# A change to a kernel

A Trainium2 kernel in raw Bass. Each change is traced through the code before it is run; then its result is given, and at the end why.

## The inputs

From the reference program:

~~~python
kernel_name = 'mk_seq_postln_d2_jaxref_r8_61ea13'
~~~

The reference program's inputs, by name, type and shape:

~~~text
L0_attn_x: float32 [1, 2048, 128]
L0_attn_Wq: float32 [128, 128]
L0_attn_bq: float32 [128]
L0_attn_Wk: float32 [128, 32]
L0_attn_bk: float32 [32]
L0_attn_Wv: float32 [128, 32]
L0_attn_bv: float32 [32]
L0_attn_Wo: float32 [128, 128]
L0_attn_bo: float32 [128]
L0_ffn_w1: float32 [128, 512]
L0_ffn_b1: float32 [512]
L0_ffn_w2: float32 [512, 128]
L0_ffn_b2: float32 [128]
L1_attn_Wq: float32 [128, 128]
L1_attn_Wk: float32 [128, 128]
L1_attn_Wv: float32 [128, 128]
L1_attn_Wo: float32 [128, 128]
L1_attn_bo: float32 [128]
L1_ffn_w1_w: float32 [512, 128]
L1_ffn_w1_s: float32 [512]
L1_ffn_w2_w: float32 [512, 128]
L1_ffn_w2_s: float32 [512]
L1_ffn_h1_w: float32 [512, 512]
L1_ffn_h1_s: float32 [512]
L1_ffn_h2_w: float32 [512, 512]
L1_ffn_h2_s: float32 [512]
L1_ffn_w3_w: float32 [128, 512]
L1_ffn_w3_s: float32 [128]
~~~

## The kernel

This version passes the check below. Parts that the changes do not touch are left out, as marked.

~~~python
from contextlib import ExitStack
import concourse.bass as bass
from concourse import mybir
F32 = mybir.dt.float32
BF16 = mybir.dt.bfloat16
ALU = mybir.AluOpType
ACT = mybir.ActivationFunctionType
AX_X = mybir.AxisListType.X
T = 2048
D = 128
H = 16
HD = D // H
P = 128
CH = 512
NC = T // CH
TPC = CH // P
NT = T // P
QUADS = H // 4
HID = 512
KH = HID // P
ROWS = 64
MROW = 6 * HD
Q_PARTS = (0, 0, 1, 0, 2, 1)
K_PARTS = (0, 1, 0, 2, 0, 1)
SCALE = float(HD) ** -0.5
EPS = 1e-5
FIRST = ["Wq", "Wqs", "Wk", "Wks", "Wv", "ident"]
FIRST_W = [D, D, D, D, D, P]
VEC = ["bq", "bqs", "bk", "bks"]
MASKS = ["mask_ts", "mask_st"]
REST = ["Wo", "W1", "W2", "Wq1", "Wk1", "Wv1", "Wo1", "A", "B", "H1", "H2", "W3"]
REST_W = [D, HID, KH * D, D, D, D, D, HID, HID, KH * HID, KH * HID, KH * D]
COLS = ["b1", "sa", "sb", "s1", "s2"]
def offsets():
    at, off = 0, {}
    for n, w in list(zip(FIRST, FIRST_W)) + [(n, 1) for n in VEC]:
        off[n] = (at, w)
        at += w
    first = at
    for n in MASKS:
        off[n] = (at, P)
        at += P
    for n, w in list(zip(REST, REST_W)) + [(n, KH) for n in COLS]:
        off[n] = (at, w)
        at += w
    return off, first, first + P * len(MASKS), at
OFF, FIRST_END, MASKS_END, PACK_W = offsets()
ROWV = ["bv", "bo", "b2", "bo1", "s3"]
def steps_of(c):
    full = [[(tile, 0, 0)] for tile in range(TPC * c)]
    diag = [[(TPC * c, 0, 0)], [(TPC * c + 1, P, 0), (TPC * c + 3, 3 * P, 3 * P)], [(TPC * c + 2, 2 * P, 0)]]
    return full + (diag[::-1] if c else diag)
STEPS = [(c, tiles) for c in range(NC) for tiles in steps_of(c)]
NSTEP = len(STEPS)
STEP0 = [min(u for u in range(NSTEP) if STEPS[u][0] == c) for c in range(NC)]
LAST = [u for u in range(NSTEP) if u + 1 == NSTEP or STEPS[u + 1][0] != STEPS[u][0]]
WIDTH = [sum(CH - t0 for _, t0, _ in tiles) for _, tiles in STEPS]
LAG = 2
SLOTS = 4
RING = 3
def blocks_of(c):
    full = [(i, j, 1, k, CH) for k in range(c) for i in range(TPC) for j in range(4)]
    return full + [(i, j, n, c, (i + 1) * P) for i, n in ((0, 4), (1, 2), (2, 1), (3, 1)) for j in range(0, 4, n)]
BLOCKS = [(c, *block) for c in range(NC) for block in blocks_of(c)]
NMAX = len(BLOCKS)
MAX_END = [max(b for b in range(NMAX) if BLOCKS[b][0] == c) + 1 for c in range(NC)]
TURN = STEP0[3] - 2
def blocks_done():
    cost = [n * width + P // 2 for _, _, _, n, _, width in BLOCKS]
    share = [sum(cost[:n]) / sum(cost) for n in range(NMAX + 1)]
    done = []
    for u in range(NSTEP + 1):
        passed = WIDTH[TURN:u] if u > TURN else WIDTH[TURN:] + WIDTH[:u]
        part = sum(passed) / sum(WIDTH)
        done.append(max(n for n in range(NMAX + 1) if share[n] <= part + 1e-9))
    return done
DONE = blocks_done()
ROWS_AT = {min(u for u in range(TURN + 1, NSTEP) if DONE[u] >= MAX_END[0]): (1, 0),
           max(STEP0[3] + 1, min(u for u in range(TURN + 1, NSTEP) if DONE[u] >= MAX_END[1])): (1, 1),
           STEP0[2] - 2: (0, 2), TURN: (0, 3)}
CUT = STEP0[2] + TPC
def start_done():
    ends = [(0, MAX_END[1] - 12), (1, MAX_END[1]), (STEP0[2] - 2, MAX_END[2]), (CUT, DONE[CUT])]
    return [a + (b - a) * (u - u0) // (u1 - u0) for (u0, a), (u1, b) in zip(ends, ends[1:]) for u in range(u0, u1)] + \
        [DONE[CUT]]
START_DONE = start_done()
START_ROWS_AT = {1: (0, 1), STEP0[2] - 2: (0, 2)}
OUT_STEP = TURN + 1
EARLY = TPC * (NC - 1)
MLP1 = [("gate", 0), ("gate", 1), ("turn", 3), ("h1", 0), ("h1", 1), ("h2", 0), ("h2", 1), ("out", 0), ("gate", 2),
        ("out", 1), ("gate", 3), ("h1", 2), ("h1", 3), ("h2", 2), ("h2", 3), ("out", 2), ("out", 3)]
def mlp1_index(kind, c):
    before = MLP1[:MLP1.index((kind, c))]
    return KH * NC + KH * len([k for k, _ in before if k not in ("out", "turn")])
def program(nc, x_in, xT_in, pack, rows, cos, sin, out):
    with ExitStack() as ctx:
        def sb(name, shape, dt=F32):
            return ctx.enter_context(nc.sbuf_tensor(name, shape, dt))
        def psum(name, shape):
            return ctx.enter_context(nc.psum_tensor(name, shape, F32))
        def sem(name):
            return ctx.enter_context(nc.semaphore(name))
        q_all = nc.dram_tensor("q_all", (H, ROWS, T), BF16).ap()
        k_all = nc.dram_tensor("k_all", (H, ROWS, T), BF16).ap()
        q_quad = q_all.rearrange("(g a h) r t -> g (h r) a t", g=QUADS, a=2)
        k_quad = k_all.rearrange("(g a h) r t -> g (h r) a t", g=QUADS, a=2)
        W = sb("W", [P, PACK_W])
        R = sb("R", [P, len(ROWV), D])
        X = sb("X", [P, NT, D])
        XB = sb("XB", [P, NT, D])
        XT = sb("XT", [P, T])
        ident16 = sb("ident16", [P, P], BF16)
        mask_ts = sb("mask_ts", [P, P], BF16)
        mask_st = sb("mask_st", [P, P], BF16)
        Qn = sb("Qn", [P, 2, 3 * CH], BF16)
        Kn = sb("Kn", [P, 2, 2, 3 * CH], BF16)
        Qr = sb("Qr", [P, 2, CH], BF16)
        Kr = sb("Kr", [P, 2, 2, T], BF16)
        V = sb("V", [P, NT, H, HD])
        Vq = sb("Vq", [P, NT, 4, 32])
        work = sb("work", [P, 8 * 1024])
        probs = work[:, :].rearrange("p (s j n) -> p s j n", s=SLOTS, j=4)
        hid = work[:, :].rearrange("p (s k n) -> p s k n", s=4, k=KH)
        O = sb("O", [P, QUADS, T])
        flat = O[:, :, :].rearrange("p g t -> p (g t)")
        uq, uk, rq, rk = (flat[:, 2 * k * CH:2 * (k + 1) * CH].rearrange("p (s n) -> p s n", s=2) for k in (0, 1, 3, 4))
        tq, tk = flat[:, 4 * CH:5 * CH], flat[:, 5 * CH:6 * CH]
        angles = work[:, 2 * T:4 * T].rearrange("p (f n) -> p f n", f=2)
        parts16 = flat[:, 10 * CH:16 * CH].bitcast(BF16).rearrange("p (s k n) -> p s k n", s=4, k=3)
        q_parts = [parts16[:, s] for s in (0, 1)]
        k_parts = [parts16[:, s] for s in (2, 3)]
        fill = work[:, 0:2 * T].bitcast(BF16).rearrange("p (f n) -> p f n", f=2)
        maxp = sb("maxp", [P, 2, 16, NC])
        mx = sb("mx", [P, 2, 16])
        mres = sb("mres", [P, 2, 16])
        nmax = sb("nmax", [P, 2, 16, 3], BF16)
        mrow = sb("mrow", [12, 2, CH], BF16)
        rden = sb("rden", [P, 2, H])
        attn = sb("attn", [P, 2, D])
        attnT = sb("attnT", [P, 2, D])
        Y = sb("Y", [P, 2, TPC, D])
        stats = sb("stats", [P, 2, TPC, 6])
        mean_var = sb("mean_var", [P, 2, TPC, 2])
        veps = sb("veps", [P, 2, TPC])
        rstd = sb("rstd", [P, 2, TPC])
        mhalf = sb("mhalf", [P, TPC])
        ST = psum("ST", [P, RING, 512])
        MX = psum("MX", [P, RING, 512])
        OT = psum("OT", [P, 512])
        MT = psum("MT", [P, 512])
        bank_of = [ST[:, 0, :], ST[:, 1, :], ST[:, 2, :], MX[:, 0, :], MX[:, 1, :], MX[:, 2, :], OT[:, :], MT[:, :]]
        half = [ST[:, 0, :], ST[:, 1, :], ST[:, 2, :], MX[:, 2, :]]
        def q_banks(L, c):
            return (half[2], None) if L else (bank_of[5 * c % 8], bank_of[(5 * c + 1) % 8])
        def k_banks(L, c):
            return (half[3], None) if L else (bank_of[(5 * c + 2) % 8], bank_of[(5 * c + 3) % 8])
        def v_bank(L, c):
            return MT[:, :] if L else bank_of[(5 * c + 4) % 8]
        def w(name, k=0, n=None):
            at, width = OFF[name]
            n = width if n is None else n
            return W[:, at + k * n:at + (k + 1) * n]
        def row(name):
            return R[:, ROWV.index(name), :]
        s_w1 = sem("s_w1")
        s_xin = sem("s_xin")
        s_masks = sem("s_masks")
        s_rest = sem("s_rest")
        s_rows = sem("s_rows")
        s_x = sem("s_x")
        s_ang = [sem("s_ang0"), sem("s_ang1")]
        s_cst = sem("s_cst")
        s_c16 = sem("s_c16")
        s_ones = sem("s_ones")
        s_proj = sem("s_proj")
        s_took = sem("s_took")
        s_rot = sem("s_rot")
        s_uq = sem("s_uq")
        s_uk = sem("s_uk")
        s_q1 = sem("s_q1")
        s_q2 = sem("s_q2")
        s_q3 = sem("s_q3")
        s_rq = sem("s_rq")
        s_k1 = sem("s_k1")
        s_k2 = sem("s_k2")
        s_k3 = sem("s_k3")
        s_rk = sem("s_rk")
        s_qst = [sem("s_qst0"), sem("s_qst1")]
        s_kst = [sem("s_kst0"), sem("s_kst1")]
        s_n = [sem(f"s_n{k}") for k in range(NC - 1)]
        s_kr = [sem(f"s_kr{k}") for k in range(NC)]
        s_qr = sem("s_qr")
        s_vq = sem("s_vq")
        s_max = sem("s_max")
        s_red = sem("s_red")
        s_comb = sem("s_comb")
        s_nmax = sem("s_nmax")
        s_mtp = sem("s_mtp")
        s_mrow = sem("s_mrow")
        s_mq = [sem("s_mq0"), sem("s_mq1")]
        s_st = sem("s_st")
# ... lines 202 to 207 left out
        s_atp = sem("s_atp")
        s_ate = sem("s_ate")
        s_wo = sem("s_wo")
        s_y = sem("s_y")
        s_yr = sem("s_yr")
        s_t3 = sem("s_t3")
        s_bn = sem("s_bn")
        s_mv = sem("s_mv")
        s_ve = sem("s_ve")
        s_rs = sem("s_rs")
        s_ln = sem("s_ln")
        s_xb = sem("s_xb")
        s_xtp = sem("s_xtp")
        s_xt = sem("s_xt")
        s_ha = sem("s_ha")
        s_hr = sem("s_hr")
        s_hb = sem("s_hb")
        s_hm = sem("s_hm")
        s_out = sem("s_out")
        block = ctx.enter_context(nc.Block())
        def q_src(c):
            return (Qn, c * CH) if c < NC - 1 else (Qr, 0)
        @block.sync
        def _(sp):
            sp.dma_start(W[:, 0:FIRST_END], pack[:, 0:FIRST_END]).then_inc(s_w1, 16)
            sp.dma_start(XT[:, 0:CH], xT_in[:, 0:CH]).then_inc(s_w1, 16)
            sp.dma_start(XT[:, CH:T], xT_in[:, CH:T]).then_inc(s_xin, 16)
            sp.wait_ge(s_cst, 2)
            for f, dst in enumerate((q_all, k_all)):
                sp.dma_start(dst[:, MROW:ROWS, :], fill[:, f, :]).then_inc(s_ones, 16)
            def store_parts(L, c):
                n = NC * L + c
                for done, parts, which, dst, landed in ((s_q3, q_parts, Q_PARTS, q_all, s_qst),
                                                        (s_k3, k_parts, K_PARTS, k_all, s_kst)):
                    sp.wait_ge(done, n + 1)
                    for term, part in enumerate(which):
                        sp.dma_start(dst[:, HD * term:HD * (term + 1), c * CH:(c + 1) * CH],
                                     parts[n % 2][:, part, :]).then_inc(landed[n % 2], 16)
            def stored(L, c):
                for landed in (s_qst[c % 2], s_kst[c % 2]):
                    sp.wait_ge(landed, 16 * 6 * (NC // 2 * L + c // 2 + 1))
            def load_near(g, k):
                sp.dma_start(Qn[:, :, k * CH:(k + 1) * CH],
                             q_quad[bass.ds(g, 1), :, :, k * CH:(k + 1) * CH].rearrange("g p a t -> (g p) a t"))\
                  .then_inc(s_n[k], 16)
                load_keys(Kn, g, k, s_n[k])
            def load_keys(K, g, k, landed):
                for h in range(2):
                    p0 = ROWS * h
                    sp.dma_start(K[p0:p0 + ROWS, :, h, k * CH:(k + 1) * CH],
                                 k_quad[bass.ds(g, 1), p0:p0 + ROWS, :, k * CH:(k + 1) * CH]
                                 .rearrange("g p a t -> (g p) a t")).then_inc(landed, 16)
            def load_last_queries(g):
                sp.dma_start(Qr[:, :, :], q_quad[bass.ds(g, 1), :, :, T - CH:T].rearrange("g p a t -> (g p) a t"))\
                  .then_inc(s_qr, 16)
            def place_max(L, g, c):
                G = QUADS * L + g
                sp.wait_ge(s_mrow, NC * G + c + 1)
                dst, at = q_src(c)
                for j in range(4):
                    p0 = ROWS * (j % 2) + MROW
                    sp.dma_start(dst[p0:p0 + 3, j // 2, at:at + CH], mrow[3 * j:3 * j + 3, c % 2, :])\
                      .then_inc(s_mq[c % 2], 16)
            def passed(L, g, u):
                sp.wait_ge(s_st, 4 * (NSTEP * (QUADS * L + g) + u))
            def back(L, g, more):
                if more:
                    passed(L, g, STEP0[2] + TPC)
                    load_near(g + 1, 0)
                    passed(L, g, STEP0[2] + 2 * TPC)
                    load_near(g + 1, 1)
                place_max(L, g, 3)
                if more:
                    passed(L, g, STEP0[3])
                    load_near(g + 1, 2)
                    place_max(L, g + 1, 0)
                    place_max(L, g + 1, 1)
                    for k in range(NC - 1):
                        passed(L, g, STEP0[3] + TPC * (k + 1))
                        load_keys(Kr, g + 1, k, s_kr[k])
                    passed(L, g, NSTEP)
                    load_last_queries(g + 1)
                    load_keys(Kr, g + 1, 3, s_kr[3])
            for L in range(2):
                store_parts(L, 0)
                for k in range(NC - 1):
                    store_parts(L, k + 1)
                    if L == 0 and k == 0:
                        sp.wait_ge(s_ones, 32)
                    stored(L, k)
                    load_near(0, k)
                place_max(L, 0, 0)
                for k in range(NC - 1):
                    load_keys(Kr, 0, k, s_kr[k])
                stored(L, NC - 1)
                load_keys(Kr, 0, NC - 1, s_kr[NC - 1])
                load_last_queries(0)
                place_max(L, 0, 1)
                place_max(L, 0, 2)
                with sp.Fori(0, QUADS - 1) as g:
                    back(L, g, True)
                    place_max(L, g + 1, 2)
                back(L, QUADS - 1, False)
            o_view = out[0].rearrange("(n p) d -> p n d", p=P)
            for c in range(NC):
                sp.wait_ge(s_ln, 3 * NC + c + 1)
                sp.dma_start(o_view[:, TPC * c:TPC * (c + 1), :], X[:, TPC * c:TPC * (c + 1), :]).then_inc(s_out, 16)
            sp.wait_ge(s_out, 16 * NC)
        @block.gpsimd
        def _(pool):
            pool.memset(fill[:, 0, :], 0.0).then_inc(s_cst, 1)
            pool.memset(fill[:, 1, :], 1.0).then_inc(s_cst, 1)
            pool.memset(mhalf[:, :], -0.5).then_inc(s_cst, 1)
            pool.memset(Vq[:, :, :, :], 0.0).then_inc(s_cst, 1)
            pool.wait_ge(s_cst, 4)
            pool.memset(Vq[:, :, :, HD:HD + 1], 1.0).then_inc(s_cst, 1)
            for h in range(2):
                pool.wait_ge(s_cst, 5 + h)
                pool.memset(Kr[ROWS * (1 - h):ROWS * (2 - h), :, h, :], 0.0).then_inc(s_cst, 1)
            pool.wait_ge(s_cst, 7)
            def add_bias(phase, name, c):
                if phase:
                    pool.wait_ge(s_ln, NC * (phase - 1) + c + 1)
                pool.tensor_tensor(XB[:, TPC * c:TPC * (c + 1), :], X[:, TPC * c:TPC * (c + 1), :],
                                   row(name).unsqueeze(1).to_broadcast([P, TPC, D]), ALU.add).then_inc(s_xb, 1)
            def split_keys(L, c):
                n = NC * L + c
                pool.wait_ge(s_k1, n + 1)
                pool.wait_ge(s_uk, n + 1)
                pool.tensor_tensor(rk[:, n % 2], uk[:, n % 2], k_parts[n % 2][:, 0, :], ALU.subtract).then_inc(s_rk, 1)
                pool.wait_ge(s_k2, n + 1)
                pool.wait_ge(s_rk, n + 1)
                pool.tensor_tensor(k_parts[n % 2][:, 2, :], rk[:, n % 2], k_parts[n % 2][:, 1, :], ALU.subtract)\
                    .then_inc(s_k3, 1)
            def take_values(L, g, k):
                pool.tensor_copy(Vq[:, TPC * k:TPC * (k + 1), :, 0:HD],
                                 V[:, TPC * k:TPC * (k + 1), bass.ds(4 * g, 4), :]).then_inc(s_vq, 1)
            def attention(L):
                with pool.Fori(0, QUADS - 1) as g:
                    for k in range(NC):
                        pool.wait_ge(s_pv, NSTEP * (QUADS * L + g) + (STEP0[3] + TPC * (k + 1) if k < 3 else NSTEP))
                        take_values(L, g + 1, k)
            def powers(phase, c):
                n = NC * phase + c
                pool.wait_ge(s_mv, n + 1)
                pool.tensor_scalar(veps[:, n % 2, :], mean_var[:, n % 2, :, 1], EPS, None, ALU.add).then_inc(s_ve, 1)
                pool.wait_ge(s_ve, n + 1)
                pool.tensor_tensor(rstd[:, n % 2, :], veps[:, n % 2, :], mhalf[:, :], ALU.pow).then_inc(s_rs, 1)
            def first_values(L):
                for k in range(NC):
                    pool.wait_ge(s_took, NC * L + k + 1)
                    take_values(L, 0, k)
            for c in range(NC):
                split_keys(0, c)
            first_values(0)
            pool.wait_ge(s_x, 16)
            pool.wait_ge(s_rows, 16)
            for c in range(NC):
                add_bias(0, "bo", c)
            attention(0)
            for c in range(NC):
                powers(0, c)
                add_bias(1, "b2", c)
            for step in range(NC + 2):
                if step < NC:
                    powers(1, step)
                if step >= 2:
                    split_keys(1, step - 2)
            first_values(1)
            for c in range(NC):
                add_bias(2, "bo1", c)
            attention(1)
            for phase in (2, 3):
                for c in range(NC):
                    powers(phase, c)
        @block.tensor
        def _(pe):
            def project(L, c):
                n = NC * L + c
                xt = XT[:, c * CH:(c + 1) * CH]
                if L:
                    pe.wait_ge(s_xt, NC + c + 1)
                    pe.wait_ge(s_uq, n)
                elif c == 0:
                    pe.wait_ge(s_w1, 32)
                else:
                    if c == 1:
                        pe.wait_ge(s_xin, 16)
                    if c >= 2:
                        pe.wait_ge(s_uk, c - 1)
                plain, swapped = q_banks(L, c)
                mm = pe.matmul(plain, w("Wq1" if L else "Wq"), xt, start=True, stop=True)
                if L == 0:
                    mm = pe.matmul(swapped, w("Wqs"), xt, start=True, stop=True)
                mm.then_inc(s_proj, 1)
                if L:
                    pe.wait_ge(s_uk, n)
                elif c:
                    pe.wait_ge(s_uq, c)
                plain, swapped = k_banks(L, c)
                mm = pe.matmul(plain, w("Wk1" if L else "Wk"), xt, start=True, stop=True)
                if L == 0:
                    mm = pe.matmul(swapped, w("Wks"), xt, start=True, stop=True)
                mm.then_inc(s_proj, 1)
                if L:
                    pe.wait_ge(s_took, n)
                    if c == 0:
                        pe.wait_ge(s_yr, NC)
                for i in range(TPC):
                    mm = pe.matmul(v_bank(L, c)[:, i * P:(i + 1) * P], XT[:, c * CH + i * P:c * CH + (i + 1) * P],
                                   w("Wv1" if L else "Wv"), start=True, stop=True)
                mm.then_inc(s_proj, 1)
            def max_block(L, g, b):
                n = NMAX * (QUADS * L + g) + b
                c, i, j0, heads, k, width = BLOCKS[b]
                Q, at = q_src(c)
                K = Kr if c == NC - 1 else Kn
                if b == 0 or BLOCKS[b - 1][0] != c:
                    if c == NC - 1:
                        pe.wait_ge(s_qr, 16 * (QUADS * L + g + 1))
                    else:
                        pe.wait_ge(s_n[c], 48 * (QUADS * L + g + 1))
                if c == NC - 1 and BLOCKS[b - 1][4] != k or b == MAX_END[2]:
                    pe.wait_ge(s_kr[k], 32 * (QUADS * L + g + 1))
                if not (L == 0 and isinstance(g, int) and g == 0 and b < RING):
                    pe.wait_ge(s_red, n - 2 if b >= RING - 1 else n - 1)
                for h in range(heads):
                    j = j0 + h
                    dst = MX[:, b % RING, h * width:(h + 1) * width]
                    mm = pe.matmul(dst, Q[:, j // 2, at + i * P:at + (i + 1) * P],
                                   K[:, j // 2, j % 2, k * CH:k * CH + width], start=True, stop=k < c)
                    if k == c:
                        mm = pe.matmul(dst[:, i * P:(i + 1) * P], ident16[:, :], mask_ts[:, :], start=False, stop=True)
                mm.then_inc(s_max, 1)
            def max_rows(L, g, c):
                n = NC * (QUADS * L + g) + c
                pe.wait_ge(s_nmax, n + 1)
                pe.wait_ge(s_mrow, n)
                for i in range(TPC):
                    mm = pe.matmul(MT[0:12, i * P:(i + 1) * P],
                                   nmax[:, c % 2, 4 * i:4 * i + 4, :].rearrange("p j k -> p (j k)"), ident16[:, :],
                                   start=True, stop=True)
                mm.then_inc(s_mtp, 1)
            def scores(L, g, u, j):
                G = QUADS * L + g
                idx = 4 * (NSTEP * G + u) + j
                c, tiles = STEPS[u]
                Q, at = q_src(c)
                K = Kr if c == NC - 1 else Kn
# ... lines 457 to 468 left out
            def sums(L, g, u, new):
                G = QUADS * L + g
# ... lines 471 to 482 left out
            def step(L, g, u, more, new):
                done = START_DONE if new else DONE
                rows_at = START_ROWS_AT if new else ROWS_AT
                first = 0 if u == TURN else done[u]
                count = done[u + 1] - first
                ahead = 1 if u >= TURN else 0
                def max_blocks(part):
                    if more or not ahead:
                        for b in range(first + count * part // 4, first + count * (part + 1) // 4):
                            max_block(L, g + ahead, b)
                scores(L, g, u, 0)
# ... lines 494 to 508 left out
            def steps(L, g, first, end, more=True, new=False):
                for u in range(first, end):
                    step(L, g, u, more, new)
            def attention(L):
                for b in range(START_DONE[0]):
                    max_block(L, 0, b)
                    if b == MAX_END[0] + RING - 1:
                        max_rows(L, 0, 0)
                steps(L, 0, 0, CUT, new=True)
                with pe.Fori(0, QUADS - 1) as g:
                    steps(L, g, CUT, NSTEP)
                    steps(L, g + 1, 0, CUT)
                steps(L, QUADS - 1, CUT, NSTEP, more=False)
                for u in range(NSTEP - LAG, NSTEP):
                    sums(L, QUADS - 1, u, False)
            def turn_sums(L, tile):
                n = NT * L + tile
                if tile == 0:
                    pe.wait_ge(s_red, NMAX * QUADS * (L + 1))
                if tile % TPC == 0:
                    pe.wait_ge(s_oe, NC * (QUADS * L + QUADS - 1) + tile // TPC + 1)
                if n >= 2:
                    pe.wait_ge(s_attn, n - 1)
                for g in range(QUADS):
                    mm = pe.transpose(MX[:, n % 2, g * P:(g + 1) * P], O[:, g, tile * P:(tile + 1) * P], w("ident"))
                mm.then_inc(s_turn, 1)
            def turn_attention(L, tile):
                n = NT * L + tile
                pe.wait_ge(s_attn, n + 1)
                if n:
                    pe.wait_ge(s_ate, n)
                pe.transpose(MX[:, 2, 0:P], attn[:, n % 2, :], w("ident")).then_inc(s_atp, 1)
# ... lines 541 to 553 left out
            def out_stages(L, tile, end, first=0):
                for stage, t in ((turn_sums, tile), (turn_attention, tile - 1), (output_product, tile - 2)):
                    if first <= t < end:
                        stage(L, t)
            def last_tiles(L):
                for tile in range(EARLY, NT + 2):
                    out_stages(L, tile, NT, EARLY)
                    if tile == EARLY:
                        pe.wait_ge(s_exp, 4 * NSTEP * QUADS * (L + 1))
                    if tile - EARLY < NC - 1:
                        channels(2 * NC * L + tile - EARLY)
            def channels(ln):
                pe.wait_ge(s_ln, ln + 1)
                pe.wait_ge(s_xt, ln)
                c = ln % NC
                for i in range(TPC):
                    mm = pe.transpose(OT[:, i * P:(i + 1) * P], X[:, TPC * c + i, :], w("ident"))
                mm.then_inc(s_xtp, 1)
            def out_product(ln, slot, weight):
                c = ln % NC
                pe.wait_ge(s_yr, ln - 1)
                for i in range(TPC):
                    for k in range(KH):
                        mm = pe.matmul(MX[:, c % 2, i * P:(i + 1) * P], hid[:, slot, k, i * P:(i + 1) * P],
                                       w(weight, k, D), start=(k == 0), stop=(k == KH - 1))
                mm.then_inc(s_y, 1)
# ... lines 580 to 609 left out
                    at = mlp1_index(kind, c)
                    if kind == "gate":
                        pe.wait_ge(s_xt, 2 * NC + c + 1)
                    elif kind == "h1":
                        pe.wait_ge(s_hm, KH * (c + 1))
                    else:
                        pe.wait_ge(s_hr, mlp1_index("h1", c) + KH)
                    for m in range(KH):
                        n = at + m
                        pe.wait_ge(s_hr, n - 1)
                        if kind == "gate":
                            pe.matmul(half[n % 2], w("A", m, P), XT[:, c * CH:(c + 1) * CH], start=True, stop=True)\
                              .then_inc(s_ha, 1)
                            b = KH * c + m
                            if b >= 2:
                                pe.wait_ge(s_hm, b - 1)
                            pe.matmul(half[2 + b % 2], w("B", m, P), XT[:, c * CH:(c + 1) * CH], start=True, stop=True)\
                              .then_inc(s_hb, 1)
                        else:
                            slot = c % 2 if kind == "h1" else 2 + c % 2
                            weight = "H1" if kind == "h1" else "H2"
                            for k in range(KH):
                                mm = pe.matmul(half[n % 2], w(weight, k, HID)[:, m * P:(m + 1) * P], hid[:, slot, k, :],
                                               start=(k == 0), stop=(k == KH - 1))
                            mm.then_inc(s_ha, 1)
            for c in range(NC):
                project(0, c)
            pe.wait_ge(s_c16, 5)
            pe.wait_ge(s_cst, 7)
            for L in range(2):
                pe.wait_ge(s_uk, NC * (L + 1))
                pe.wait_ge(s_took, NC * (L + 1))
                attention(L)
                last_tiles(L)
                (mlp1 if L else mlp0_and_project)()
        @block.scalar
        def _(act):
            def split(L, c):
                n = NC * L + c
                which = ((uq, rq, q_parts, s_uq, s_rq, s_q1, s_q2, s_qst, SCALE),
                         (uk, rk, k_parts, s_uk, s_rk, s_k1, s_k2, s_kst, 1.0))
                for u, _, parts, ready, _, one, _, landed, scale in which:
                    act.wait_ge(ready, n + 1)
                    if n >= 2:
                        act.wait_ge(landed[n % 2], 96 * (n // 2))
                    act.activation(parts[n % 2][:, 0, :], u[:, n % 2], ACT.Copy, scale=scale).then_inc(one, 1)
                for _, r, parts, _, rest, _, two, _, _ in which:
                    act.wait_ge(rest, n + 1)
                    act.activation(parts[n % 2][:, 1, :], r[:, n % 2], ACT.Copy).then_inc(two, 1)
            def keep_rows(L, g, c):
                n = NC * (QUADS * L + g) + c
                act.wait_ge(s_mtp, n + 1)
                act.activation(mrow[:, c % 2, :], MT[0:12, :], ACT.Copy).then_inc(s_mrow, 1)
            def keep_sums(L, g, c):
                act.wait_ge(s_pv, NSTEP * (QUADS * L + g) + LAST[c] + 1)
                act.activation(O[:, bass.ds(g, 1), c * CH:(c + 1) * CH].rearrange("p g t -> p (g t)"), OT[:, :],
                               ACT.Copy).then_inc(s_oe, 1)
            def steps(L, g, first, end, more=True, new=False):
                G = QUADS * L + g
                rows_at = START_ROWS_AT if new else ROWS_AT
                for u in range(first, end):
                    c = STEPS[u][0]
                    for j in range(4):
                        if j == 2 and u == STEP0[c] + LAG - 1 and not (new and c == 0):
                            keep_sums(L, *((g, c - 1) if c else (g - 1, NC - 1)))
                        if j == 2 and u in rows_at and (more or not rows_at[u][0]):
                            keep_rows(L, g + rows_at[u][0], rows_at[u][1])
                        if j == 3 and not more and 0 <= u - OUT_STEP - 1 < EARLY:
                            keep_attention(L, u - OUT_STEP - 1)
                        act.wait_ge(s_st, 4 * (NSTEP * G + u) + j + 1)
                        if not (new and u < SLOTS):
                            act.wait_ge(s_pv, NSTEP * G + u - SLOTS + 1)
                        act.activation(probs[:, u % SLOTS, j, 0:WIDTH[u]], ST[:, (4 * u + j) % RING, 0:WIDTH[u]],
                                       ACT.Exp).then_inc(s_exp, 1)
            def keep_channels(ln):
                act.wait_ge(s_xtp, ln + 1)
                c = ln % NC
                act.activation(XT[:, c * CH:(c + 1) * CH], OT[:, :], ACT.Copy).then_inc(s_xt, 1)
            def keep_attention(L, tile):
                n = NT * L + tile
                act.wait_ge(s_atp, n + 1)
                if n >= 2:
                    act.wait_ge(s_wo, n - 1)
                act.activation(attnT[:, n % 2, :], MX[:, 2, 0:P], ACT.Copy).then_inc(s_ate, 1)
            def last_tiles(L):
                for tile in range(EARLY, NT):
                    if tile - EARLY < NC - 1:
                        keep_channels(2 * NC * L + tile - EARLY)
                    keep_attention(L, tile)
# ... lines 699 to 712 left out
            def mlp1():
                for kind, c in MLP1:
# ... lines 715 to 722 left out
                    for m in range(KH):
# ... lines 724 to 731 left out
                        else:
                            act.activation(hid[:, c % 2, m, :], half[n % 2], ACT.Gelu,
                                           scale=w("s2", m, 1)).then_inc(s_hr, 1)
            for f, table in enumerate((cos, sin)):
                act.dma_start(angles[:, f, 0:CH], table[:, 0:CH]).then_inc(s_ang[0], 16)
            act.dma_start(R[:, :, :].rearrange("p a b -> p (a b)"), rows.partition_broadcast(P)).then_inc(s_rows, 16)
            for f, table in enumerate((cos, sin)):
                act.dma_start(angles[:, f, CH:T], table[:, CH:T]).then_inc(s_ang[1], 16)
            act.dma_start(W[:, FIRST_END:MASKS_END], pack[:, FIRST_END:MASKS_END]).then_inc(s_masks, 16)
# ... lines 741 to 755 left out
        def _(dve):
            def project(L, c):
                n = NC * L + c
                if L == 0 and c < 2:
                    dve.wait_ge(s_ang[c], 32)
                for qk, (u, t, ready, name, banks) in enumerate(((uq, tq, s_uq, "bq", q_banks(L, c)),
                                                                 (uk, tk, s_uk, "bk", k_banks(L, c)))):
                    u = u[:, n % 2]
                    dve.wait_ge(s_proj, 3 * n + qk + 1)
                    if n >= 2:
                        dve.wait_ge(s_k3 if qk else s_q3, n - 1)
                    if L == 0:
                        dve.scalar_tensor_tensor(u, banks[0], w(name), angles[:, 0, c * CH:(c + 1) * CH], ALU.add,
                                                 ALU.mult)
                        dve.scalar_tensor_tensor(t, banks[1], w(name + "s"), angles[:, 1, c * CH:(c + 1) * CH],
                                                 ALU.add, ALU.mult).then_inc(s_rot, 1)
                        dve.wait_ge(s_rot, 2 * n + qk + 1)
                        dve.tensor_tensor(u, u, t, ALU.add).then_inc(ready, 1)
                    else:
                        dve.tensor_copy(u, banks[0]).then_inc(ready, 1)
                dve.wait_ge(s_proj, 3 * n + 3)
                dst = V[:, TPC * c:TPC * (c + 1), :, :].rearrange("p n h d -> p n (h d)")
                src = v_bank(L, c).rearrange("p (n e) -> p n e", n=TPC)
                if L == 0:
                    if c == 0:
                        dve.wait_ge(s_rows, 16)
                    dve.tensor_tensor(dst, src, row("bv").unsqueeze(1).to_broadcast([P, TPC, D]), ALU.add)\
                       .then_inc(s_took, 1)
                else:
                    dve.tensor_copy(dst, src).then_inc(s_took, 1)
                if c:
                    third_part(L, c - 1)
                dve.wait_ge(s_q1, n + 1)
                dve.wait_ge(s_uq, n + 1)
                dve.scalar_tensor_tensor(rq[:, n % 2], uq[:, n % 2], SCALE, q_parts[n % 2][:, 0, :], ALU.mult,
                                         ALU.subtract).then_inc(s_rq, 1)
            def third_part(L, c):
                n = NC * L + c
                dve.wait_ge(s_q2, n + 1)
                dve.wait_ge(s_rq, n + 1)
                dve.tensor_tensor(q_parts[n % 2][:, 2, :], rq[:, n % 2], q_parts[n % 2][:, 1, :], ALU.subtract)\
                   .then_inc(s_q3, 1)
            def max_chunk(L, g, c):
                G = QUADS * L + g
# ... lines 800 to 818 left out
            def branch(ln, product_done, count):
# ... lines 820 to 826 left out
                else:
                    dve.tensor_tensor(y, bank, row("s3").unsqueeze(1).to_broadcast([P, TPC, D]), ALU.mult)\
                       .then_inc(s_t3, 1)
                    dve.wait_ge(s_t3, c + 1)
# ... lines 831 to 839 left out
            def normalise(ln):
                c = ln % NC
                dve.wait_ge(s_rs, ln + 1)
                for i in range(TPC):
                    ins = dve.tensor_scalar(X[:, TPC * c + i, :], Y[:, ln % 2, i, :], mean_var[:, ln % 2, i, 0:1],
                                            rstd[:, ln % 2, i:i + 1], ALU.subtract, ALU.mult)
                ins.then_inc(s_ln, 1)
            def attention_out(L):
                for tile in range(NT):
                    n = NT * L + tile
                    dve.wait_ge(s_turn, n + 1)
                    bank = MX[:, n % 2, :].rearrange("p (h e) -> p h e", h=H)
                    dve.reciprocal(rden[:, n % 2, :], bank[:, :, HD]).then_inc(s_rden, 1)
                    dve.wait_ge(s_rden, n + 1)
                    if n >= 2:
                        dve.wait_ge(s_atp, n - 1)
                    dve.tensor_tensor(attn[:, n % 2, :].rearrange("p (h e) -> p h e", h=H), bank[:, :, 0:HD],
                                      rden[:, n % 2, :].unsqueeze(2).to_broadcast([P, H, HD]), ALU.mult)\
                       .then_inc(s_attn, 1)
                    for c in range(NC - 1):
# ... lines 860 to 863 left out
                            normalise(ln)
                branch(2 * NC * L + 3, s_wo, NT * (L + 1))
                normalise(2 * NC * L + 3)
            def mlp0_and_project():
                for step in range(1, NC + 3):
                    if step <= NC:
                        branch(NC + step - 1, s_y, step)
                    if step >= 3:
                        project(1, step - 3)
                    if step <= NC:
                        normalise(NC + step - 1)
                third_part(1, NC - 1)
            def mlp1():
                for kind, c in MLP1:
                    if kind == "gate":
                        for m in range(KH):
                            b = KH * c + m
                            dve.wait_ge(s_hb, b + 1)
                            dve.wait_ge(s_hr, mlp1_index("gate", c) + m + 1)
                            h = hid[:, c % 2, m, :]
                            dve.scalar_tensor_tensor(h, half[2 + b % 2], w("sb", m, 1), h, ALU.mult, ALU.mult)\
                               .then_inc(s_hm, 1)
                    if kind == "out":
                        branch(3 * NC + c, s_y, NC + c + 1)
                        normalise(3 * NC + c)
            for h in range(2):
                dve.memset(Kn[ROWS * (1 - h):ROWS * (2 - h), :, h, :], 0.0).then_inc(s_c16, 1)
            dve.wait_ge(s_w1, 32)
            dve.tensor_copy(ident16[:, :], w("ident")).then_inc(s_c16, 1)
            for c in range(NC):
                project(0, c)
            third_part(0, NC - 1)
            dve.wait_ge(s_masks, 16)
            dve.tensor_copy(mask_ts[:, :], w("mask_ts")).then_inc(s_c16, 1)
            dve.tensor_copy(mask_st[:, :], w("mask_st")).then_inc(s_c16, 1)
            for L in range(2):
                for c in range(NC):
                    max_chunk(L, 0, c)
                with dve.Fori(0, QUADS - 1) as g:
                    for c in range(NC):
                        max_chunk(L, g + 1, c)
                attention_out(L)
                (mlp1 if L else mlp0_and_project)()
def kernel(**inputs):
    import numpy as np
    import concourse.bacc as bacc
    from concourse import mybir as mb
    from concourse.bass_utils import run_bass_kernel_spmd
    a = {k: np.ascontiguousarray(v) for k, v in inputs.items()}
    pair = np.arange(D) ^ 1
    spread = (np.arange(H) // 4)[:, None] * HD + np.arange(HD)[None]
    spread = spread.reshape(-1)
    def tiles(m):
        return m.reshape(-1, P, m.shape[1]).transpose(1, 0, 2).reshape(P, -1)
    def cols(v):
        return v.reshape(-1, P).T
    low = np.float32(-1e30)
    later = np.arange(P)[None, :] > np.arange(P)[:, None]
    freq = np.exp(-(np.arange(0, HD, 2, dtype=np.float32) / np.float32(HD)) * np.log(np.float32(10000.0)))
    angle = np.arange(T, dtype=np.float32)[None, :] * freq.astype(np.float32)[(np.arange(D) % HD) // 2][:, None]
    sign = np.where(np.arange(D) % 2 == 0, -1.0, 1.0)[:, None]
    cos = np.cos(angle.astype(np.float64)).astype(np.float32)
# ... lines 926 to 941 left out
    for name, (at, width) in OFF.items():
        pack[:, at:at + width] = m[name]
    rows = np.concatenate([bv, a["L0_attn_bo"], a["L0_ffn_b2"], a["L1_attn_bo"], a["L1_ffn_w3_s"]])[None, :]
    arrays = {"x_in": a["L0_attn_x"], "xT_in": np.ascontiguousarray(a["L0_attn_x"][0].T), "pack": pack, "rows": rows,
              "cos": cos, "sin": sin}
    nc = bacc.Bacc("TRN2", target_bir_lowering=False, num_devices=1)
    args = [nc.dram_tensor(k, v.shape, mb.dt.from_np(v.dtype), kind="ExternalInput").ap() for k, v in arrays.items()]
    args.append(nc.dram_tensor("y_out", (1, T, D), mb.dt.float32, kind="ExternalOutput").ap())
# ... lines 950 to 953 left out
~~~

## The check

Each version is built for the chip and then run in the instruction-level simulator with its race detector on. The run must end, and the outputs must be finite and agree with the reference within bounds. A version can fail by a data race, a semaphore race, a deadlock, NaN or inf, wrong values, a read of memory that it has not written, or a refusal by the build. The simulator fills memory that was never written with NaN and refuses most reads of bytes that still belong to an earlier tile.

## Change 1, to the kernel above

~~~diff
--- before.py
+++ after.py
@@ -19,9 +19,9 @@
 HID = 512
 KH = HID // P
 ROWS = 64
-MROW = 6 * HD
-Q_PARTS = (0, 0, 1, 0, 2, 1)
-K_PARTS = (0, 1, 0, 2, 0, 1)
+TERMS = 6
+MROW = TERMS * HD
+RUNS = ((0, 3, 0, 0), (3, 2, 1, 0), (5, 1, 2, 0))
 SCALE = float(HD) ** -0.5
 EPS = 1e-5
 FIRST = ["Wq", "Wqs", "Wk", "Wks", "Wv", "ident"]
@@ -100,10 +100,9 @@
             return ctx.enter_context(nc.psum_tensor(name, shape, F32))
         def sem(name):
             return ctx.enter_context(nc.semaphore(name))
-        q_all = nc.dram_tensor("q_all", (H, ROWS, T), BF16).ap()
-        k_all = nc.dram_tensor("k_all", (H, ROWS, T), BF16).ap()
-        q_quad = q_all.rearrange("(g a h) r t -> g (h r) a t", g=QUADS, a=2)
-        k_quad = k_all.rearrange("(g a h) r t -> g (h r) a t", g=QUADS, a=2)
+        q_all = nc.dram_tensor("q_all", (D, TERMS, T), BF16).ap()
+        k_all = nc.dram_tensor("k_all", (D, TERMS, T), BF16).ap()
+        q_quad, k_quad = (x.rearrange("(g a h d) r t -> g h (d r) a t", g=QUADS, a=2, h=2) for x in (q_all, k_all))
         W = sb("W", [P, PACK_W])
         R = sb("R", [P, len(ROWV), D])
         X = sb("X", [P, NT, D])
@@ -129,7 +128,6 @@
         parts16 = flat[:, 10 * CH:16 * CH].bitcast(BF16).rearrange("p (s k n) -> p s k n", s=4, k=3)
         q_parts = [parts16[:, s] for s in (0, 1)]
         k_parts = [parts16[:, s] for s in (2, 3)]
-        fill = work[:, 0:2 * T].bitcast(BF16).rearrange("p (f n) -> p f n", f=2)
         maxp = sb("maxp", [P, 2, 16, NC])
         mx = sb("mx", [P, 2, 16])
         mres = sb("mres", [P, 2, 16])
@@ -171,7 +169,6 @@
         s_ang = [sem("s_ang0"), sem("s_ang1")]
         s_cst = sem("s_cst")
         s_c16 = sem("s_c16")
-        s_ones = sem("s_ones")
         s_proj = sem("s_proj")
         s_took = sem("s_took")
         s_rot = sem("s_rot")
@@ -232,34 +229,32 @@
             sp.dma_start(W[:, 0:FIRST_END], pack[:, 0:FIRST_END]).then_inc(s_w1, 16)
             sp.dma_start(XT[:, 0:CH], xT_in[:, 0:CH]).then_inc(s_w1, 16)
             sp.dma_start(XT[:, CH:T], xT_in[:, CH:T]).then_inc(s_xin, 16)
-            sp.wait_ge(s_cst, 2)
-            for f, dst in enumerate((q_all, k_all)):
-                sp.dma_start(dst[:, MROW:ROWS, :], fill[:, f, :]).then_inc(s_ones, 16)
             def store_parts(L, c):
                 n = NC * L + c
-                for done, parts, which, dst, landed in ((s_q3, q_parts, Q_PARTS, q_all, s_qst),
-                                                        (s_k3, k_parts, K_PARTS, k_all, s_kst)):
+                for done, parts, dst, landed in ((s_q3, q_parts, q_all, s_qst), (s_k3, k_parts, k_all, s_kst)):
                     sp.wait_ge(done, n + 1)
-                    for term, part in enumerate(which):
-                        sp.dma_start(dst[:, HD * term:HD * (term + 1), c * CH:(c + 1) * CH],
-                                     parts[n % 2][:, part, :]).then_inc(landed[n % 2], 16)
+                    for term, terms, q_part, k_part in RUNS:
+                        if dst is q_all:
+                            src = parts[n % 2][:, q_part:q_part + 1, :].to_broadcast([P, terms, CH])
+                        else:
+                            src = parts[n % 2][:, k_part:k_part + terms, :]
+                        sp.dma_start(dst[:, term:term + terms, c * CH:(c + 1) * CH], src).then_inc(landed[n % 2], 16)
             def stored(L, c):
                 for landed in (s_qst[c % 2], s_kst[c % 2]):
-                    sp.wait_ge(landed, 16 * 6 * (NC // 2 * L + c // 2 + 1))
-            def load_near(g, k):
-                sp.dma_start(Qn[:, :, k * CH:(k + 1) * CH],
-                             q_quad[bass.ds(g, 1), :, :, k * CH:(k + 1) * CH].rearrange("g p a t -> (g p) a t"))\
-                  .then_inc(s_n[k], 16)
-                load_keys(Kn, g, k, s_n[k])
+                    sp.wait_ge(landed, 16 * len(RUNS) * (NC // 2 * L + c // 2 + 1))
+            def load(dst, quad, g, h, k, landed):
+                sp.dma_start(dst, quad[bass.ds(g, 1), h, :, :, k * CH:(k + 1) * CH].rearrange("g p a t -> (g p) a t"))\
+                  .then_inc(landed, 16)
             def load_keys(K, g, k, landed):
                 for h in range(2):
-                    p0 = ROWS * h
-                    sp.dma_start(K[p0:p0 + ROWS, :, h, k * CH:(k + 1) * CH],
-                                 k_quad[bass.ds(g, 1), p0:p0 + ROWS, :, k * CH:(k + 1) * CH]
-                                 .rearrange("g p a t -> (g p) a t")).then_inc(landed, 16)
+                    load(K[ROWS * h:ROWS * h + MROW, :, h, k * CH:(k + 1) * CH], k_quad, g, h, k, landed)
+            def load_near(g, k):
+                for h in range(2):
+                    load(Qn[ROWS * h:ROWS * h + MROW, :, k * CH:(k + 1) * CH], q_quad, g, h, k, s_n[k])
+                load_keys(Kn, g, k, s_n[k])
             def load_last_queries(g):
-                sp.dma_start(Qr[:, :, :], q_quad[bass.ds(g, 1), :, :, T - CH:T].rearrange("g p a t -> (g p) a t"))\
-                  .then_inc(s_qr, 16)
+                for h in range(2):
+                    load(Qr[ROWS * h:ROWS * h + MROW, :, :], q_quad, g, h, NC - 1, s_qr)
             def place_max(L, g, c):
                 G = QUADS * L + g
                 sp.wait_ge(s_mrow, NC * G + c + 1)
@@ -293,10 +288,13 @@
                 for k in range(NC - 1):
                     store_parts(L, k + 1)
                     if L == 0 and k == 0:
-                        sp.wait_ge(s_ones, 32)
+                        sp.wait_ge(s_c16, 4)
+                        sp.wait_ge(s_cst, 2)
                     stored(L, k)
                     load_near(0, k)
                 place_max(L, 0, 0)
+                if L == 0:
+                    sp.wait_ge(s_cst, 9)
                 for k in range(NC - 1):
                     load_keys(Kr, 0, k, s_kr[k])
                 stored(L, NC - 1)
@@ -315,16 +313,16 @@
             sp.wait_ge(s_out, 16 * NC)
         @block.gpsimd
         def _(pool):
-            pool.memset(fill[:, 0, :], 0.0).then_inc(s_cst, 1)
-            pool.memset(fill[:, 1, :], 1.0).then_inc(s_cst, 1)
+            pool.memset(Qn[:, :, :], 0.0).then_inc(s_cst, 1)
+            pool.memset(Qr[:, :, :], 0.0).then_inc(s_cst, 1)
             pool.memset(mhalf[:, :], -0.5).then_inc(s_cst, 1)
             pool.memset(Vq[:, :, :, :], 0.0).then_inc(s_cst, 1)
             pool.wait_ge(s_cst, 4)
             pool.memset(Vq[:, :, :, HD:HD + 1], 1.0).then_inc(s_cst, 1)
-            for h in range(2):
-                pool.wait_ge(s_cst, 5 + h)
-                pool.memset(Kr[ROWS * (1 - h):ROWS * (2 - h), :, h, :], 0.0).then_inc(s_cst, 1)
-            pool.wait_ge(s_cst, 7)
+            def rest_of_keys(h, part):
+                p0, rows, value = ((ROWS * (1 - h), ROWS, 0.0), (ROWS * h + ROWS // 2, ROWS // 2, 1.0))[part]
+                pool.wait_ge(s_cst, 5 + 2 * h + part)
+                pool.memset(Kr[p0:p0 + rows, :, h, :], value).then_inc(s_cst, 1)
             def add_bias(phase, name, c):
                 if phase:
                     pool.wait_ge(s_ln, NC * (phase - 1) + c + 1)
@@ -359,6 +357,9 @@
                     take_values(L, 0, k)
             for c in range(NC):
                 split_keys(0, c)
+                pool.wait_ge(s_k3, c + 1)
+                rest_of_keys(*divmod(c, 2))
+                pool.wait_ge(s_cst, 6 + c)
             first_values(0)
             pool.wait_ge(s_x, 16)
             pool.wait_ge(s_rows, 16)
@@ -424,9 +425,9 @@
                 K = Kr if c == NC - 1 else Kn
                 if b == 0 or BLOCKS[b - 1][0] != c:
                     if c == NC - 1:
-                        pe.wait_ge(s_qr, 16 * (QUADS * L + g + 1))
+                        pe.wait_ge(s_qr, 32 * (QUADS * L + g + 1))
                     else:
-                        pe.wait_ge(s_n[c], 48 * (QUADS * L + g + 1))
+                        pe.wait_ge(s_n[c], 64 * (QUADS * L + g + 1))
                 if c == NC - 1 and BLOCKS[b - 1][4] != k or b == MAX_END[2]:
                     pe.wait_ge(s_kr[k], 32 * (QUADS * L + g + 1))
                 if not (L == 0 and isinstance(g, int) and g == 0 and b < RING):
@@ -634,8 +635,8 @@
                             mm.then_inc(s_ha, 1)
             for c in range(NC):
                 project(0, c)
-            pe.wait_ge(s_c16, 5)
-            pe.wait_ge(s_cst, 7)
+            pe.wait_ge(s_c16, 7)
+            pe.wait_ge(s_cst, 9)
             for L in range(2):
                 pe.wait_ge(s_uk, NC * (L + 1))
                 pe.wait_ge(s_took, NC * (L + 1))
@@ -651,7 +652,7 @@
                 for u, _, parts, ready, _, one, _, landed, scale in which:
                     act.wait_ge(ready, n + 1)
                     if n >= 2:
-                        act.wait_ge(landed[n % 2], 96 * (n // 2))
+                        act.wait_ge(landed[n % 2], 16 * len(RUNS) * (n // 2))
                     act.activation(parts[n % 2][:, 0, :], u[:, n % 2], ACT.Copy, scale=scale).then_inc(one, 1)
                 for _, r, parts, _, rest, _, two, _, _ in which:
                     act.wait_ge(rest, n + 1)
@@ -888,6 +889,7 @@
                         normalise(3 * NC + c)
             for h in range(2):
                 dve.memset(Kn[ROWS * (1 - h):ROWS * (2 - h), :, h, :], 0.0).then_inc(s_c16, 1)
+                dve.memset(Kn[ROWS * h + ROWS // 2:ROWS * (h + 1), :, h, :], 1.0).then_inc(s_c16, 1)
             dve.wait_ge(s_w1, 32)
             dve.tensor_copy(ident16[:, :], w("ident")).then_inc(s_c16, 1)
             for c in range(NC):
~~~

### Trace

1. Hunks in order.
   - Constants: `Q_PARTS`/`K_PARTS` become `RUNS`, `TERMS = 6`; `MROW` stays 48.
   - DRAM: `q_all`, `k_all` become (D, TERMS, T), viewed as `g h (d r) a t`.
   - `fill` and `s_ones` are removed.
   - Sync queue: three stores per side, loads of 48 partitions per half, new waits on `s_c16` and `s_cst`.
   - Pool: memsets of `Qn`, `Qr`; the `Kr` memsets move between the `split_keys` calls, four of them.
   - PE: `s_qr` 32, `s_n` 64, `s_c16` 7, `s_cst` 9.
   - Act: landed count becomes 48 per pair. DVE: two memsets of 1.0 into `Kn`.

2. Term pairing. `RUNS = ((0, 3, 0, 0), (3, 2, 1, 0), (5, 1, 2, 0))` gives (q,k) pairs 00, 01, 02, 10, 11, 20. The old tuples gave 00, 01, 10, 02, 20, 11. The set is the same; a contraction does not care about row order as long as q and k share it.

3. Layout. Partition 8·head+d of `parts` goes to `q_all[8·head+d, term]`. Since D = 4·2·2·8, the head is 4g+2a+h, and `max_block` reads `Q[:, j // 2]` and `K[:, j // 2, j % 2]`, so j = 2a+h. Row 6d+r has one stride T because d strides 6T. Each load moves [1, 48, 2, 512] into partitions 64h..64h+47, with `g` of size one merged. The DRAM run per row is 512 bf16 elements, contiguous. The broadcast q source has shape [128, terms, 512], a repeated source, which the Trainium skill's DMA page permits.

4. Counts. `load_near` issues two query and two key loads on `s_n[k]`: 4·16 = 64 per quad, matching `64 * (QUADS * L + g + 1)`. `load_last_queries` issues two, matching 32. `load_keys` alone keeps `s_kr` at 32. A store set gives 3·16 = 48; for n = 2, act waits 48, for n = 6 it waits 144, the three earlier even sets. `stored(1, 3)` waits 48·(2+1+1) = 192 on the odd semaphore, the sets of n = 1, 3, 5, 7. All agree.

5. Constants of `s_cst`. Pool increments: `Qn` 1, `Qr` 2, `mhalf` 3, `Vq` 4, ones of `Vq` 5. Then `rest_of_keys(*divmod(c, 2))` waits 5, 6, 7, 8 and raises to 9. Partitions: `Kr[64:128, :, 0]` zero, `Kr[32:64, :, 0]` one, `Kr[0:64, :, 1]` zero, `Kr[96:128, :, 1]` one. These four are disjoint, cover the tensor, and start at multiples of 32. On DVE, `Kn` takes four memsets of the same form, `s_c16` 4, then ident 5, masks 7. PE waits 7 and 9, both reachable.

6. Could loads land before the constants? Rows 64h+32..64h+47 are set to one and then overwritten by key terms. Before the first `load_near`, sync executes `sp.wait_ge(s_c16, 4)` and `sp.wait_ge(s_cst, 2)`; before the first `Kr` load, `sp.wait_ge(s_cst, 9)`. `Qr` is covered by the 2. Each load comes after its memsets.

7. Deadlock around `s_cst` 9? PE needs 9 before any max block; pool reaches 9 after `split_keys(0, 3)`, which needs act's `split` of n = 3, which needs the landed stores of n = 1. All `store_parts(0, 0..3)` are issued before `place_max(L, 0, 0)`, the first sync wait that depends on the PE attention. `load_near` waits only for stores and early constants. No cycle appears. The new `pool.wait_ge(s_k3, c + 1)` waits for pool's own prior instruction, which needs nothing later.

8. Removal of `fill`. It occupied `work[:, 0:2T]`; `angles` is `work[:, 2T:4T]`, untouched. `probs` slots are still written by exp before being read by the printed order. Every row of the new DRAM tensors is written by the runs (terms 0..5), and loads wait `stored`. No unwritten byte of DRAM is read.

9. Rows 48..63 of the queries. Previously each load copied all 64 rows per half, so rows 48..63 came back as 0.0 for every quad before `place_max` put three rows there. Now `load(Qn[ROWS * h:ROWS * h + MROW ...` writes rows 0..47 only, and the zero memset happens once. Question: what does `max_block(L, 1, b)` read at rows 48..50? It reads `Q[:, j // 2, ...]` over all 128 partitions against K rows equal to 1.0, so the stale `mrow` of quad 0, same j, is added. The max pass of quad g+1 sees S − m(g) rather than S.

10. Consequence by hand. For quad 0 of layer 0 the rows are zero and m = max0. Quad 1: row maximum of S − max0, so m = max1 − max0. `place_max` overwrites the three rows, so scores become S − max1 + max0. Quad 2: m = max2 − max1 + max0; quad 3: max3 − max2 + max1 − max0. Layer 1 quad 0 subtracts the leftover from layer 0 in the same way. The quantity is one number per query row and head, in every key column, so numerator and denominator of `attention_out` both scale by the same exp(m_old).

11. Does the scaling cancel? `dve.reciprocal(rden..., bank[:, :, HD])` takes the sum column and `bank[:, :, 0:HD]` is multiplied by it, so the common factor divides out exactly up to rounding. The three bf16 parts of `nmax` lose nothing relative to their size, and the softmax is invariant to their error anyway. The mask adds low values (−1e30) and stays masked. What remains is overflow or underflow of exp when the alternating sum of maxima approaches about ±88. The generator of the inputs is not printed, so score size is not known; with normalised activations, per-head width 8 and SCALE 0.354, maxima of a few units are usual, giving factors within fp32.

12. Does keeping those rows create a race? `place_max(g+1, c)` overwrites bytes that the scores of quad g read. It waits `s_mrow`, which follows the max blocks of (g+1, c); those wait `s_n[c]` at the new count, and `load_near` for that chunk followed `passed(L, g, ...)`. For chunk 3 the same holds through `s_qr` and `passed(L, g, NSTEP)`. The PE read of stale rows follows the older `place_max`, provided `scores` waits on `s_mq`; that wait is in lines left out, and is unchanged.

13. Partial visibility. `scores`, `sums`, `step` and `max_chunk` are partly left out; nothing printed in them depends on the removed names.

14. Weighing. Layout, counts, constants and order all close. The riskiest new access is the max pass reading rows 48..50 left over from the previous quad; its effect is a per-row shift, closed by the division by the sum column in `attention_out`. It would fail, as inf or NaN, only if scores are large. That the kernel spends a whole pass on maxima leaves some weight there. The forecast is that the version passes, with an overflow as the main alternative.

Verdict before the run: it passes the check (chance of passing: 62 in 100).

### Result

The version passed the check.

## Why change 1 passed

A near version failed with a data race:

~~~text
RaceCondition: Serialization hazard (Pool instruction with Q7 core 4 writing SBUF partitions 64-79 then Pool instruction with Q7 core 0 writing SBUF partitions 64-79): the earlier instruction is Pool instruction #12 and engine Pool is only synchronized with Pool instructions through #11 when the current instruction issues; two Q7 cores both reading, or both writing, the same 16 SBUF partitions at the same time can corrupt data and hang the Pool engine (seen on trn2 hardware). Make the Pool engine wait for the earlier instruction's completion before it issues the current one.
Earlier instruction:
[cut]
~~~

From that version to this one:

~~~diff
--- before.py
+++ after.py
@@ -358,4 +358,5 @@
             for c in range(NC):
                 split_keys(0, c)
+                pool.wait_ge(s_k3, c + 1)
                 rest_of_keys(*divmod(c, 2))
                 pool.wait_ge(s_cst, 6 + c)
~~~

The easiest break is in the Pool queue, where the `Kr` memsets now sit between the `split_keys` calls. `split_keys` ends with a subtract into `k_parts[n % 2][:, 2, :]`, over partitions 0 to 127, so core 4 writes 64-79. The next memset, `rest_of_keys(0, 0)`, has `p0 = 64`; counted from its start partition, core 0 writes 64-79. Its own wait, `pool.wait_ge(s_cst, 5 + 2 * h + part)`, asks only for 5, which the earlier memsets alone supply and which says nothing of the subtract.

`pool.wait_ge(s_k3, c + 1)` waits for that subtract's completion. The near version lacks only this line, and its message names cores 4 and 0 on 64-79. The earlier instruction's text is cut, but of the four memsets only the one at c = 0 starts at 64, so the pair is likely this one. In the other direction `pool.wait_ge(s_cst, 6 + c)` holds the next `split_keys`.

The deciding rule comes from the message: two cores must not both write the same 16 partitions without a wait. The Trainium skill's GPSIMD page likewise says consecutive Pool instructions are no barrier between cores. In the kernel before the change all `Kr` memsets ended before `split_keys`, behind `pool.wait_ge(s_cst, 7)`.

On a chip. No chip run of this version is shown, and a pass in the simulator leaves that open.

The trace in hindsight. The forecast was right, but the line that protects the run was not credited. Step 7 met `pool.wait_ge(s_k3, c + 1)` and tested it for deadlock only; no step compared the Q7 core maps.

Step 5 is false in "cover the tensor": the memsets write partitions 64-127 and 32-63 for h = 0, 0-63 and 96-127 for h = 1. Partitions 0-31 and 64-95 respectively get their data from `load_keys`, which writes 0-47 and 64-111.

Steps 9 to 11 found a real shift that the division cancels; the pass settles overflow for the test's inputs only. Larger scores: not run. Step 11's "maxima of a few units" was a guess; step 12 rested on the left-out lines of `scores`.

To carry over. When Pool instructions are interleaved whose operands start at different partitions, count each one's Q7 cores from its start partition, and check that a completion wait separates neighbours whose different cores touch the same 16 partitions.
